# Prologue reordering: tile 0's query/key projection moved ahead of tile 1's attention tail, with tile 1's PSUM and SBUF scratch relocated and an early Exp table load

A Trainium2 kernel in raw Bass, reviewed for correctness before it was run.

## The reference

~~~python
import numpy as np
import jax
import jax.numpy as jnp
def _softmax(x, axis=-1):
    return jax.nn.softmax(x, axis=axis)
def _gelu(x):
    return jax.nn.gelu(x, approximate=True)
def _silu(x):
    return jax.nn.silu(x)
def _sigmoid(x):
    return jax.nn.sigmoid(x)
def _layernorm(x, axis=-1, eps=1e-05):
    m = jnp.mean(x, axis=axis, keepdims=True)
    v = jnp.var(x, axis=axis, keepdims=True)
    return (x - m) / jnp.sqrt(v + eps)
def _scatter_add(tgt, idx, src, axis=0):
    return tgt.at[idx].add(src)
def _segment_sum(src, seg, n):
    return jax.ops.segment_sum(src, seg, n)
kernel_name = 'mk_xattn_ffn_d1_seqx_r8_ef2634'
def setup_inputs(seed: int=0):
    np.random.seed(seed)
    _w = jnp.asarray
    def _rec_inputs():
        import jax
        import jax.numpy as jnp
        _rk = jax.random.key(seed)
        x = -0.0005207 + 1.001 * jax.random.normal(jax.random.fold_in(_rk, 1), (16, 64, 128), jnp.float32)
        _lenS = 64 - jax.random.randint(jax.random.fold_in(_rk, 7), (16,), 0, max(1, 64 // 4) + 1, jnp.int32)
        _lenS2 = 64 - jax.random.randint(jax.random.fold_in(_rk, 8), (16,), 0, max(1, 64 // 4) + 1, jnp.int32)
        _ctx_1024P = jax.random.normal(jax.random.fold_in(_rk, 11), (16, 16, 128), jnp.float32)
        _ctx_1024c = jax.random.dirichlet(jax.random.fold_in(_rk, 511), 0.3 * jnp.ones((16,), jnp.float32), (16, 64))
        _ctx_1024t = jnp.einsum('bsk,bkd->bsd', _ctx_1024c, _ctx_1024P)
        _ctx_1024t = _ctx_1024t * jax.lax.rsqrt(jnp.mean(jnp.square(_ctx_1024t)) + 1e-12) * 0.953939
        ctx_1024 = -1.52775e-05 + 0.999936 * (_ctx_1024t + 0.3 * jax.random.normal(jax.random.fold_in(_rk, 611), (16, 64, 128), jnp.float32))
        _validS = jnp.arange(64)[None, :] < _lenS[:, None]
        _validS2 = jnp.arange(64)[None, :] < _lenS2[:, None]
        _causal = jnp.tril(jnp.ones((64, 64), dtype=bool))
        mask_BxS2_ik0 = jnp.where(jnp.broadcast_to(_validS2[:, :], (16, 64)), 0, 1).astype(jnp.int32)
        return (x, ctx_1024, mask_BxS2_ik0)
    x, ctx_1024, mask_BxS2_ik0 = _rec_inputs()
    def _L0_xattn_setup():
        import jax, jax.numpy as jnp
        import numpy as np
        DIM = 128
        HEADS = 16
        HEAD_DIM = DIM // HEADS
        SCALE = HEAD_DIM ** (-0.5)
        MASK_FILL = -1000000000.0
        def layer_norm(x, gamma, beta, eps=1e-05):
            mu = jnp.mean(x, axis=-1, keepdims=True)
            var = jnp.var(x, axis=-1, keepdims=True)
            return (x - mu) * jax.lax.rsqrt(var + eps) * gamma + beta
        key = jax.random.key(seed)
        ks = jax.random.split(key, 10)
        B, N1, N2, C = (8, 32, 512, DIM)
        s = C ** (-0.5)
        return {'x': jax.random.normal(ks[0], (B, N1, C), jnp.float32), 'kv': jax.random.normal(ks[1], (B, N2, C), jnp.float32), 'padding_mask': jax.random.randint(ks[2], (B, N2), 0, 2, jnp.int32), 'w_q': jax.random.normal(ks[3], (C, C), jnp.float32) * s, 'w_kv': jax.random.normal(ks[4], (C, 2 * C), jnp.float32) * s, 'w_proj': jax.random.normal(ks[5], (C, C), jnp.float32) * s, 'b_proj': jnp.zeros((C,), jnp.float32), 'g_x': jnp.ones((C,), jnp.float32), 'b_x': jnp.zeros((C,), jnp.float32), 'g_kv': jnp.ones((C,), jnp.float32), 'b_kv': jnp.zeros((C,), jnp.float32)}
    _L0_xattn_all = _L0_xattn_setup()
    _L0_xattn_in = {k: v for k, v in _L0_xattn_all.items() if k in ('w_q', 'w_kv', 'w_proj', 'b_proj', 'g_x', 'b_x', 'g_kv', 'b_kv')}
    del _L0_xattn_all
    def _L0_ffn_setup():
        import jax, jax.numpy as jnp
        import numpy as np
        D, H, P, E, K, F = (128, 16, 64, 8, 2, 512)
        B, S = (2, 256)
        NROT = 32
        BASE = 10000.0
        EPS = 1e-05
        def _ln(x, g, b):
            m = jnp.mean(x, -1, keepdims=True)
            v = jnp.mean(jnp.square(x - m), -1, keepdims=True)
            return (x - m) * jax.lax.rsqrt(v + EPS) * g + b
        def _rope(x):
            xr, xp = (x[..., :NROT], x[..., NROT:])
            half = NROT // 2
            inv = BASE ** (-jnp.arange(half, dtype=jnp.float32) / half)
            ang = jnp.arange(x.shape[2], dtype=jnp.float32)[:, None] * inv[None, :]
            cos, sin = (jnp.cos(ang), jnp.sin(ang))
            x1, x2 = (xr[..., :half], xr[..., half:])
            xr = jnp.concatenate([x1 * cos - x2 * sin, x1 * sin + x2 * cos], -1)
            return jnp.concatenate([xr, xp], -1)
        def _gate(x, Wsel):
            s = jax.nn.sigmoid(jnp.einsum('bsd,hed->bhse', x, Wsel))
            _, idx = jax.lax.top_k(s, K)
            mask = jax.nn.one_hot(idx, E, dtype=s.dtype).sum(-2)
            return s * mask
        def _moe_attn(x, Wq, Wk, Wv, Wo, Wsel_v, Wsel_o):
            q = _rope(jnp.einsum('bsd,hdp->bhsp', x, Wq))
            k = _rope(jnp.einsum('bsd,hdp->bhsp', x, Wk))
            gv = _gate(x, Wsel_v)
            v = jnp.einsum('bsd,bhse,hedp->bhsp', x, gv, Wv)
            att = jax.nn.softmax(jnp.einsum('bhsp,bhtp->bhst', q, k) / np.sqrt(P), axis=-1)
            o = jnp.einsum('bhst,bhtp->bhsp', att, v)
            go = _gate(x, Wsel_o)
            return jnp.einsum('bhsp,bhse,hepd->bsd', o, go, Wo)
        key = jax.random.key(seed)
        ks = jax.random.split(key, 10)
        f = lambda k, sh: jax.random.normal(k, sh, jnp.float32) * 0.02
        return dict(src=jax.random.normal(ks[0], (B, S, D), jnp.float32), Wq=f(ks[1], (H, D, P)), Wk=f(ks[2], (H, D, P)), Wv=f(ks[3], (H, E, D, P)), Wo=f(ks[4], (H, E, P, D)), Wsel_v=f(ks[5], (H, E, D)), Wsel_o=f(ks[6], (H, E, D)), ln1_g=jnp.ones(D, jnp.float32), ln1_b=jnp.zeros(D, jnp.float32), ln2_g=jnp.ones(D, jnp.float32), ln2_b=jnp.zeros(D, jnp.float32), W1=f(ks[7], (D, F)), b1=jnp.zeros(F, jnp.float32), W2=f(ks[8], (F, D)), b2=jnp.zeros(D, jnp.float32))
    _L0_ffn_all = _L0_ffn_setup()
    _L0_ffn_in = {k: v for k, v in _L0_ffn_all.items() if k in ('Wq', 'Wk', 'Wv', 'Wo', 'Wsel_v', 'Wsel_o', 'ln1_g', 'ln1_b', 'ln2_g', 'ln2_b', 'W1', 'b1', 'W2', 'b2')}
    del _L0_ffn_all
    return {'x': x, 'ctx_1024': ctx_1024, 'mask_BxS2_ik0': mask_BxS2_ik0, 'L0_xattn_w_q': _L0_xattn_in['w_q'], 'L0_xattn_w_kv': _L0_xattn_in['w_kv'], 'L0_xattn_w_proj': _L0_xattn_in['w_proj'], 'L0_xattn_b_proj': _L0_xattn_in['b_proj'], 'L0_xattn_g_x': _L0_xattn_in['g_x'], 'L0_xattn_b_x': _L0_xattn_in['b_x'], 'L0_xattn_g_kv': _L0_xattn_in['g_kv'], 'L0_xattn_b_kv': _L0_xattn_in['b_kv'], 'L0_ffn_Wq': _L0_ffn_in['Wq'], 'L0_ffn_Wk': _L0_ffn_in['Wk'], 'L0_ffn_Wv': _L0_ffn_in['Wv'], 'L0_ffn_Wo': _L0_ffn_in['Wo'], 'L0_ffn_Wsel_v': _L0_ffn_in['Wsel_v'], 'L0_ffn_Wsel_o': _L0_ffn_in['Wsel_o'], 'L0_ffn_ln1_g': _L0_ffn_in['ln1_g'], 'L0_ffn_ln1_b': _L0_ffn_in['ln1_b'], 'L0_ffn_ln2_g': _L0_ffn_in['ln2_g'], 'L0_ffn_ln2_b': _L0_ffn_in['ln2_b'], 'L0_ffn_W1': _L0_ffn_in['W1'], 'L0_ffn_b1': _L0_ffn_in['b1'], 'L0_ffn_W2': _L0_ffn_in['W2'], 'L0_ffn_b2': _L0_ffn_in['b2']}
def reference(x, ctx_1024, mask_BxS2_ik0, L0_xattn_w_q, L0_xattn_w_kv, L0_xattn_w_proj, L0_xattn_b_proj, L0_xattn_g_x, L0_xattn_b_x, L0_xattn_g_kv, L0_xattn_b_kv, L0_ffn_Wq, L0_ffn_Wk, L0_ffn_Wv, L0_ffn_Wo, L0_ffn_Wsel_v, L0_ffn_Wsel_o, L0_ffn_ln1_g, L0_ffn_ln1_b, L0_ffn_ln2_g, L0_ffn_ln2_b, L0_ffn_W1, L0_ffn_b1, L0_ffn_W2, L0_ffn_b2):
    import jax
    import jax.numpy as jnp
    def _L0_xattn_ref(x, kv, padding_mask, w_q, w_kv, w_proj, b_proj, g_x, b_x, g_kv, b_kv):
        import jax, jax.numpy as jnp
        import numpy as np
        DIM = 128
        HEADS = 16
        HEAD_DIM = DIM // HEADS
        SCALE = HEAD_DIM ** (-0.5)
        MASK_FILL = -1000000000.0
        def layer_norm(x, gamma, beta, eps=1e-05):
            mu = jnp.mean(x, axis=-1, keepdims=True)
            var = jnp.var(x, axis=-1, keepdims=True)
            return (x - mu) * jax.lax.rsqrt(var + eps) * gamma + beta
        B, N1, C = x.shape
        N2 = kv.shape[1]
        xn = layer_norm(x, g_x, b_x)
        kvn = layer_norm(kv, g_kv, b_kv)
        q = (xn @ w_q).reshape(B, N1, HEADS, HEAD_DIM).transpose(0, 2, 1, 3)
        kv_proj = (kvn @ w_kv).reshape(B, N2, 2, HEADS, HEAD_DIM).transpose(2, 0, 3, 1, 4)
        k, v = (kv_proj[0], kv_proj[1])
        attn = jnp.einsum('bhqd,bhkd->bhqk', q, k) * SCALE
        mask = padding_mask[:, None, None, :]
        attn = jnp.where(mask == 0, MASK_FILL, attn)
        attn = jax.nn.softmax(attn, axis=-1)
        out = jnp.einsum('bhqk,bhkd->bhqd', attn, v)
        out = out.transpose(0, 2, 1, 3).reshape(B, N1, C)
        return out @ w_proj + b_proj
    def _L0_ffn_ref(src, Wq, Wk, Wv, Wo, Wsel_v, Wsel_o, ln1_g, ln1_b, ln2_g, ln2_b, W1, b1, W2, b2):
        import jax, jax.numpy as jnp
        import numpy as np
        D, H, P, E, K, F = (128, 16, 64, 8, 2, 512)
        B, S = (2, 256)
        NROT = 32
        BASE = 10000.0
        EPS = 1e-05
        def _ln(x, g, b):
            m = jnp.mean(x, -1, keepdims=True)
            v = jnp.mean(jnp.square(x - m), -1, keepdims=True)
            return (x - m) * jax.lax.rsqrt(v + EPS) * g + b
        def _rope(x):
            xr, xp = (x[..., :NROT], x[..., NROT:])
            half = NROT // 2
            inv = BASE ** (-jnp.arange(half, dtype=jnp.float32) / half)
            ang = jnp.arange(x.shape[2], dtype=jnp.float32)[:, None] * inv[None, :]
            cos, sin = (jnp.cos(ang), jnp.sin(ang))
            x1, x2 = (xr[..., :half], xr[..., half:])
            xr = jnp.concatenate([x1 * cos - x2 * sin, x1 * sin + x2 * cos], -1)
            return jnp.concatenate([xr, xp], -1)
        def _gate(x, Wsel):
            s = jax.nn.sigmoid(jnp.einsum('bsd,hed->bhse', x, Wsel))
            _, idx = jax.lax.top_k(s, K)
            mask = jax.nn.one_hot(idx, E, dtype=s.dtype).sum(-2)
            return s * mask
        def _moe_attn(x, Wq, Wk, Wv, Wo, Wsel_v, Wsel_o):
            q = _rope(jnp.einsum('bsd,hdp->bhsp', x, Wq))
            k = _rope(jnp.einsum('bsd,hdp->bhsp', x, Wk))
            gv = _gate(x, Wsel_v)
            v = jnp.einsum('bsd,bhse,hedp->bhsp', x, gv, Wv)
            att = jax.nn.softmax(jnp.einsum('bhsp,bhtp->bhst', q, k) / np.sqrt(P), axis=-1)
            o = jnp.einsum('bhst,bhtp->bhsp', att, v)
            go = _gate(x, Wsel_o)
            return jnp.einsum('bhsp,bhse,hepd->bsd', o, go, Wo)
        src2 = _moe_attn(src, Wq, Wk, Wv, Wo, Wsel_v, Wsel_o)
        src = src + src2
        src = _ln(src, ln1_g, ln1_b)
        src2 = jax.nn.relu(src @ W1 + b1) @ W2 + b2
        src = src + src2
        return _ln(src, ln2_g, ln2_b)
    x = x + _L0_xattn_ref(_layernorm(x, axis=-1), ctx_1024, mask_BxS2_ik0, L0_xattn_w_q, L0_xattn_w_kv, L0_xattn_w_proj, L0_xattn_b_proj, L0_xattn_g_x, L0_xattn_b_x, L0_xattn_g_kv, L0_xattn_b_kv)
    x = x + _L0_ffn_ref(_layernorm(x, axis=-1), L0_ffn_Wq, L0_ffn_Wk, L0_ffn_Wv, L0_ffn_Wo, L0_ffn_Wsel_v, L0_ffn_Wsel_o, L0_ffn_ln1_g, L0_ffn_ln1_b, L0_ffn_ln2_g, L0_ffn_ln2_b, L0_ffn_W1, L0_ffn_b1, L0_ffn_W2, L0_ffn_b2)
    return x
_drawn_inputs = setup_inputs
def setup_inputs(seed=0):
    import zlib
    import numpy as np
    out = dict(_drawn_inputs(seed))
    spreads = {'L0_xattn_b_proj': (0.0, 0.1),
     'L0_xattn_g_x': (1.0, 0.2),
     'L0_xattn_b_x': (0.0, 0.295),
     'L0_xattn_g_kv': (1.0, 0.2),
     'L0_xattn_b_kv': (0.0, 0.1),
     'L0_ffn_ln1_g': (1.0, 0.2),
     'L0_ffn_ln1_b': (0.0, 0.1),
     'L0_ffn_ln2_g': (1.0, 0.2),
     'L0_ffn_ln2_b': (0.0, 0.1),
     'L0_ffn_b1': (0.0, 0.629),
     'L0_ffn_b2': (0.0, 0.1)}
    factors = {'L0_ffn_Wq': 8.0,
     'L0_ffn_Wk': 8.0,
     'L0_ffn_Wv': 3.541,
     'L0_ffn_Wo': 3.506,
     'L0_ffn_Wsel_v': 5.36,
     'L0_ffn_Wsel_o': 4.065}
    for name, (base, spread) in spreads.items():
        noise = np.random.default_rng([zlib.crc32(name.encode()), seed]).standard_normal(out[name].shape)
        drawn = base * np.exp(spread * noise) if base else spread * noise
        out[name] = jnp.asarray(drawn.astype(out[name].dtype))
    for name, factor in factors.items():
        out[name] = (out[name] * factor).astype(out[name].dtype)
    return out
~~~

## The kernel before

This version passed the check below.

Parts that the change does not touch are left out, as marked.

~~~python
from contextlib import ExitStack
import numpy as np
import concourse.bass as bass
from concourse import mybir
F32 = mybir.dt.float32
F32R = mybir.dt.float32r
BF16 = mybir.dt.bfloat16
I32 = mybir.dt.int32
ALU = mybir.AluOpType
ACT = mybir.ActivationFunctionType
AX_X = mybir.AxisListType.X
P = 128
BATCH, SEQ, DIM = 16, 64, 128
TILES = BATCH * SEQ // P
XH, XD = 16, 8
H, HD, E = 16, 64, 8
HP = H // 2
NROT, HALF_ROT = 32, 16
FF = 512
HALVES, HTOK = 2, 512
HT = HTOK // P
QUARTERS, QTOK = 4, 256
QT = QTOK // P
QUADS = H // 4
SPLITS = 3
EPS = 1e-5
FILL = 1e9
BIG = 1e30
C_ID, C_BLK, C_COS, C_SIN, C_RANK, C_END = 0, 128, 132, 164, 196, 204
# ... lines 30 to 55 left out
class Count:
    def __init__(self, sem, per, first=0):
        self.sem, self.per, self.first = sem, per, first
    def at(self, i, k=None):
        return i * self.per + (self.per if k is None else k) + self.first
class QuarterCount:
    def __init__(self, shared, last, per):
        self.shared, self.last, self.per = shared, last, per
    def of(self, n):
        return self.last if n == QUARTERS - 1 else self.shared
    def at(self, n, k=None):
        before = 0 if n == QUARTERS - 1 else n * self.per
        return self.of(n), before + (self.per if k is None else k)
class Room:
    def __init__(self, hat, nT, kT, v, qd, p, mx, att, rc, o, oT, X, X0, X1):
        self.hat, self.nT, self.kT, self.v, self.qd, self.p, self.mx = hat, nT, kT, v, qd, p, mx
        self.att, self.rc, self.o, self.oT, self.X, self.X0, self.X1 = att, rc, o, oT, X, X0, X1
def build(nc, x, ctx_in, mask, w_q, w_kv, w_proj, b_proj, g_x, b_x, g_kv, b_kv, Wq, Wk, Wv, Wo,
          Wsel_v, Wsel_o, ln1_g, ln1_b, ln2_g, ln2_b, W1, b1, W2, b2, const, const_sel, const_fill, const_idb, out):
    st = ExitStack()
    with st:
        def sb(name, shape, dt=F32):
            return st.enter_context(nc.sbuf_tensor(name, shape, dt))
        def sem(name, per=1, first=0):
            return Count(st.enter_context(nc.semaphore(name)), per, first)
        def quarter_sem(name, per=1):
            return QuarterCount(st.enter_context(nc.semaphore(name)), st.enter_context(nc.semaphore(name + "_last")), per)
        cst = sb("cst", [P, C_END])
        ident = cst[:, C_ID:C_ID + P]
        head_block = cst[:, C_BLK:C_BLK + 4]
        cos_t, sin_t = cst[:, C_COS:C_COS + NROT], cst[:, C_SIN:C_SIN + NROT]
        rank_t = cst[:, C_RANK:C_RANK + E]
        identb = sb("identb", [P, P], BF16)
        fill_row = sb("fill_row", [SPLITS, P], BF16)
        masked = sb("masked", [SPLITS, TILES, P], BF16)
        wq_sb = sb("wq_sb", [P, DIM])
        wkv_sb = sb("wkv_sb", [P, 2 * DIM])
        wproj_sb = sb("wproj_sb", [P, DIM])
        Wq_sb = sb("Wq_sb", [P, H, HD])
        Wk_sb = sb("Wk_sb", [P, H, HD])
        wsel_sb = sb("wsel_sb", [P, 2 * H * E])
        cols = sb("cols", [P, 16])
        COL = {n: cols[:, k:k + 1] for k, n in enumerate(
            ["g_x", "b_x", "g_kv", "b_kv", "ln1_g", "ln1_b", "b2"])}
        b1_sb = cols[:, 8:12]
        rows = sb("rows", [P, 3, DIM])
        powers = sb("powers", [P, 2 * TILES])
        eps_t = sb("eps_t", [P, 2 * TILES])
        x_all = sb("x_all", [P, TILES, DIM])
        c_all = sb("c_all", [P, TILES, DIM])
        src_all, x2_all = c_all, x_all
        keep_k = sb("keep_k", [P, TILES, P], BF16)
        oT_all = sb("oT_all", [P, HP, TILES * P])
        wv_raw = oT_all[:, :, :].rearrange("p a (b n) -> p (a b) n", b=2)
        goT_all = sb("goT_all", [P, QUADS, TILES * P], BF16)
        x_bn = sb("x_bn", [P, 2, TILES, 6])
        x_mv = sb("x_mv", [P, 2, TILES, 2])
        x_ve = sb("x_ve", [P, 2, TILES])
        x_r = sb("x_r", [P, 2, TILES])
        x_hat = sb("x_hat", [P, 2, DIM])
        x_nT = sb("x_nT", [P, 2, P])
        x_kT = sb("x_kT", [P, P])
        x_v = sb("x_v", [P, XH, XD + 1])
        x_qd = sb("x_qd", [P, 2, 2, 2, SEQ])
        x_p = sb("x_p", [P, XH, SEQ])
        x_mx = sb("x_mx", [P, XH])
        x_att = sb("x_att", [P, XH, P])
        x_rc = sb("x_rc", [P, XH])
        x_o = sb("x_o", [P, XH, XD])
        x_oT = sb("x_oT", [P, P])
        f_bn = sb("f_bn", [P, 6])
# ... lines 127 to 155 left out
        with ExitStack() as phase_1:
            def sb_1(name, shape, dt=F32):
                return phase_1.enter_context(nc.sbuf_tensor(name, shape, dt))
            wv_hi = sb_1("wv_hi", [P, H, E * HD], F32R)
            wv_lo = sb_1("wv_lo", [P, H, E * HD], F32R)
            qk = sb_1("qk", [P, 2 * H, HD])
            kT = sb_1("kT", [P, HP, P])
            p_f = sb_1("p_f", [P, H, SEQ])
        with ExitStack() as arrival:
            big_w = arrival.enter_context(nc.sbuf_tensor("big_w", [P, H, E * HD], F32))
# ... lines 166 to 168 left out
        g_lo = sb("g_lo", [P, 4, HTOK], F32R)
        rot_c = kT[:].rearrange("p k t -> p (k t)").rearrange("p (h n) -> p h n", n=NROT)
        rot_s = p_f[:].rearrange("p h s -> p (h s)").rearrange("p (h n) -> p h n", n=NROT)
        o_sb = x_p
        gy_flat = gy[:].rearrange("p k e n -> p (k e n)")
        mask_k = gy_flat[:, 0:TILES * P].bitcast(I32).rearrange("p (t s) -> p t s", t=TILES)
        wsel_raw = gy_flat[:, TILES * P:TILES * P + 2 * DIM].rearrange("p (a d) -> p a d", a=2)
        sel = x_att[:, 0:8, :].rearrange("p h s -> p (h s)").bitcast(BF16).rearrange("p (a m) -> p a m", m=P)
        W1_sb = x_att[:, 8:12, :].rearrange("p h s -> p (h s)")
        W2_sb = x_att[:, 12:16, :]
        ps = st.enter_context(nc.psum_tensor("ps", [P, 8, 512], F32))
        Y = [ps[:, 0, :], ps[:, 1, :]]
        A = ps[:, 2:4, :].rearrange("p a b -> p (a b)")
        T = ps[:, 4:6, :].rearrange("p a b -> p (a b)")
        X = ps[:, 6:8, :].rearrange("p a b -> p (a b)")
        X0, X1 = ps[:, 6, :], ps[:, 7, :]
        room = Room(hat=x_hat, nT=x_nT, kT=x_kT, v=x_v, qd=x_qd, p=x_p, mx=x_mx, att=x_att, rc=x_rc,
                    o=x_o, oT=x_oT, X=X, X0=X0, X1=X1)
        spare = qk[:].rearrange("p h n -> p (h n)")
        beside_room = Room(
            hat=spare[:, 0:2 * P].rearrange("p (a d) -> p a d", a=2),
            nT=spare[:, 2 * P:4 * P].rearrange("p (a d) -> p a d", a=2),
            kT=spare[:, 4 * P:5 * P], oT=spare[:, 5 * P:6 * P],
            o=spare[:, 6 * P:7 * P].rearrange("p (h d) -> p h d", d=XD),
            qd=spare[:, 8 * P:12 * P].rearrange("p (b a h s) -> p b a h s", b=2, a=2, h=2),
            v=v[:, :, HD - XD:HD + 1], p=p_f, mx=f_mx, att=att, rc=f_rc,
            X=T, X0=ps[:, 4, :], X1=ps[:, 5, :])
        def at_room(j):
            return beside_room if isinstance(j, int) and j == 1 else room
        loads = {n: sem("ld_" + n) for n in
                 ["const", "sel", "x", "ctx", "mask", "vec", "xw", "qk", "wsel", "ff", "idb"]}
        ld_wv = [sem(f"ld_wv{k}") for k in range(4)]
        ld_wo = [sem(f"ld_wo{k}") for k in range(4)]
        wv_rounded, wv_split, wv_split_dve = sem("wv_rounded"), sem("wv_split"), sem("wv_split_dve")
        ready_w, set_dve, set_pool, set_t = sem("ready_w"), sem("set_dve"), sem("set_pool"), sem("set_t")
        HEAD_TILES = 2
        xs_bn, xs_mv, xs_r, xs_hat = sem("xs_bn"), sem("xs_mv"), sem("xs_r", 7), sem("xs_hat", 2)
        xs_tp, xs_n, xs_proj = sem("xs_tp"), sem("xs_n", 2), sem("xs_proj")
        xs_qk, xs_sa, xs_s = sem("xs_qk", 3), sem("xs_sa", 2), sem("xs_s")
        xs_mx, xs_sub, xs_e, xs_pt = sem("xs_mx"), sem("xs_sub"), sem("xs_e"), sem("xs_pt")
        xs_att, xs_pv, xs_rc, xs_o = sem("xs_att", 2), sem("xs_pv"), sem("xs_rc"), sem("xs_o")
        xs_ot, xs_otc, xs_pj, xs_x2 = sem("xs_ot"), sem("xs_otc"), sem("xs_pj"), sem("xs_x2")
        xs_b = sem("xs_b")
        fs_bn, fs_mv, fs_r, fs_src = sem("fs_bn"), sem("fs_mv"), sem("fs_r", 2), sem("fs_src", 2)
# ... lines 213 to 222 left out
        STEPS = HP * E
        VEC_LOADS, FF_LOADS = 5, 11
        p_res, p_bc, p_gm, p_fin = sem("p_res"), sem("p_bc", STEPS), sem("p_gm", STEPS), sem("p_fin", STEPS)
        wo_rounded, wo_split, p_hi = sem("wo_rounded"), sem("wo_split"), sem("p_hi", STEPS)
        WO_PIECES = H // 2
        AHEAD = 4
# ... lines 229 to 243 left out
        block = st.enter_context(nc.Block())
        def first(i):
            return isinstance(i, int) and i == 0
        x_tok = x.rearrange("(t b) s d -> (b s) t d", b=2)
# ... lines 248 to 256 left out
        BC = [ps[:, 1, :], ps[:, 6, :], ps[:, 7, :]]
# ... lines 258 to 268 left out
        def _(sp):
# ... lines 270 to 284 left out
            row(0, b_proj, "vec")
            sp.dma_start(wsel_raw[:, 0, :], Wsel_v.rearrange("h e d -> (h e) d")).then_inc(loads["wsel"].sem, 16)
            sp.dma_start(wsel_raw[:, 1, :], Wsel_o.rearrange("h e d -> (h e) d")).then_inc(loads["wsel"].sem, 16)
            sp.dma_start(Wq_sb[:], Wq.rearrange("h d p -> d h p")).then_inc(loads["qk"].sem, 16)
            sp.dma_start(Wk_sb[:], Wk.rearrange("h d p -> d h p")).then_inc(loads["qk"].sem, 16)
            for k in range(4):
                for h in range(4 * k, 4 * k + 4):
# ... lines 292 to 316 left out
        def _(pe):
            def x_transpose(j):
                r = at_room(j)
                pe.wait_ge(xs_hat.sem, xs_hat.at(j))
                pe.transpose(r.X0[:, 0:P], r.hat[:, 0, :], ident)
                pe.transpose(r.X0[:, P:2 * P], r.hat[:, 1, :], ident).then_inc(xs_tp.sem, 1)
            def x_project(j):
                r = at_room(j)
# ... lines 325 to 329 left out
            def x_scores(j, half):
# ... lines 331 to 344 left out
                if half == 0:
# ... lines 346 to 352 left out
                    four_heads(2).then_inc(xs_sa.sem, 1)
                else:
                    pe.wait_ge(xs_sa.sem, xs_sa.at(j, 2))
                    four_heads(1)
                    four_heads(3).then_inc(xs_s.sem, 1)
            def x_ptrans(j):
                r = at_room(j)
                pe.wait_ge(xs_e.sem, xs_e.at(j))
                for k in range(8):
                    mm = pe.transpose(r.X[:, P * k:P * k + P], r.p[:, 2 * k:2 * k + 2, :].rearrange(
                        "p h s -> p (h s)"), ident)
                mm.then_inc(xs_pt.sem, 1)
            def x_values(j, half):
# ... lines 366 to 368 left out
                for h in range(XH // 2 * half, XH // 2 * (half + 1)):
                    mm = pe.matmul(r.X0[:, (XD + 1) * h:(XD + 1) * (h + 1)], r.att[:, h, :], r.v[:, h, :],
                                   start=True, stop=True)
                if half == 1:
                    mm.then_inc(xs_pv.sem, 1)
            def x_otrans(j):
                r = at_room(j)
                pe.wait_ge(xs_o.sem, xs_o.at(j))
                pe.transpose(r.X1[:, 0:P], r.o[:, :, :].rearrange("p h d -> p (h d)"), ident).then_inc(xs_ot.sem, 1)
            def x_out(j):
                r = at_room(j)
                pe.wait_ge(xs_otc.sem, xs_otc.at(j))
                pe.matmul(r.X1[:, P:2 * P], r.oT[:], wproj_sb[:], start=True, stop=True).then_inc(xs_pj.sem, 1)
            def g_transpose(g):
                pe.wait_ge(fs_src.sem, fs_src.at(g))
                pe.transpose(X1[:, 3 * P:4 * P], src_s[:], ident).then_inc(g_tp.sem, 1)
            def g_logits(g):
                pe.wait_ge(g_srcT.sem, g_srcT.at(g))
                pe.matmul(X1[:, P:3 * P], srcT_next[:], wsel_sb[:], start=True, stop=True).then_inc(g_g.sem, 1)
            def f_project(i):
                pe.wait_ge(f_srcT.sem, f_srcT.at(i, 1))
                if first(i):
                    pe.wait_ge(xs_x2.sem, xs_x2.at(1))
                else:
                    pe.wait_ge(f_att.sem, f_att.at(i, 0))
                    pe.wait_ge(f_sub.sem, f_sub.at(i, 0))
                for w, dst, done in ((Wq_sb, T, f_q), (Wk_sb, A, f_k)):
                    for c in range(2):
                        mm = pe.matmul(dst[:, 512 * c:512 * c + 512], srcT[:],
                                       w[:, 8 * c:8 * c + 8, :].rearrange("p h s -> p (h s)"),
                                       start=True, stop=True)
                    mm.then_inc(done.sem, 1)
            def f_value(i, h):
                if h < 2 and not first(i):
                    pe.wait_ge(f_vg.sem, f_vg.at(i, h - 1))
                if h >= 2:
                    pe.wait_ge(f_vg.sem, f_vg.at(i, h - 1))
                if h == 0:
                    pe.wait_ge(f_low.sem, f_low.at(i))
                    if first(i):
                        pe.wait_ge(wv_split.sem, 3)
                        pe.wait_ge(wv_split_dve.sem, 5)
                pe.matmul(Y[h % 2], srcT_hi[:], wv_hi[:, h, :], start=True, stop=False)
                pe.matmul(Y[h % 2], srcT_hi[:], wv_lo[:, h, :], start=False, stop=False)
                pe.matmul(Y[h % 2], srcT_lo[:], wv_hi[:, h, :], start=False, stop=True).then_inc(f_y.sem, 1)
            def f_turn(i, half, dst, done):
                pe.wait_ge(f_ra.sem, f_ra.at(i, 2 * half + 2))
                for k in range(8):
                    mm = pe.transpose(dst[:, P * k:P * k + P],
                                      qk[:, H * half + 2 * k:H * half + 2 * k + 2, :].rearrange(
                                          "p h s -> p (h s)"), ident)
                mm.then_inc(done.sem, 1)
            def f_qtrans(i):
                if not first(i):
                    pe.wait_ge(f_on.sem, f_on.at(i, 0))
                f_turn(i, 0, A, f_qt)
            def f_ktrans(i):
                if not first(i):
                    pe.wait_ge(f_otev.sem, f_otev.at(i, 0))
                f_turn(i, 1, T, f_kt)
            def f_scores(i, half):
# ... lines 430 to 432 left out
                for k in range(HP // 2 * half, HP // 2 * (half + 1)):
                    for b in range(2):
                        at = SEQ * (2 * k + b)
                        mm = pe.matmul(A[:, at:at + SEQ], q_bd[:, k, b].rearrange("p h s -> p (h s)"),
                                       kT[:, k, SEQ * b:SEQ * b + SEQ], start=True, stop=True)
                if half == 1:
                    mm.then_inc(f_s.sem, 1)
            def f_ptrans(i):
                pe.wait_ge(f_e.sem, f_e.at(i))
                for k in range(8):
                    mm = pe.transpose(T[:, P * k:P * k + P], p_f[:, 2 * k:2 * k + 2, :].rearrange(
                        "p h s -> p (h s)"), ident)
                mm.then_inc(f_pt.sem, 1)
            def f_gtrans(i):
                pe.wait_ge(f_go.sem, f_go.at(i))
                if not (isinstance(i, int) and i == TILES - 1):
                    pe.wait_ge(g_lg.sem, g_lg.at(i + 1))
                x1 = X1.bitcast(BF16)
                for q in range(QUADS):
                    mm = pe.transpose(x1[:, P * (q + 2):P * (q + 3)],
                                      go3[:, q].rearrange("p h s e -> p (h s e)"), identb[:])
                mm.then_inc(f_gt.sem, 1)
            def d_values(i, half):
                if half == 0:
                    pe.wait_ge(f_att.sem, f_att.at(i))
                    pe.wait_ge(f_es.sem, f_es.at(i))
                    if not (isinstance(i, int) and i == TILES - 1):
                        pe.wait_ge(f_qkev.sem, f_qkev.at(i + 1))
                for h in range(H // 2 * half, H // 2 * (half + 1)):
                    mm = pe.matmul(ps[:, 2 + h // 7, (HD + 1) * (h % 7):(HD + 1) * (h % 7 + 1)],
                                   att[:, h, :], v[:, h, :], start=True, stop=True)
                if half == 1:
                    mm.then_inc(f_pv.sem, 1)
            def d_otrans(i):
                pe.wait_ge(f_on.sem, f_on.at(i))
                for k in range(HP):
                    mm = pe.transpose(T[:, P * k:P * k + P],
                                      o_sb[:, 2 * k:2 * k + 2, :].rearrange("p h s -> p (h s)"), ident)
                mm.then_inc(f_ot.sem, 1)
            def tile(i, d, g, x):
                f_project(i)
                beside = {
                    0: [(x_transpose, x)], 1: [(d_values, d, 0)], 2: [(g_transpose, g), (d_values, d, 1)],
                    3: [(g_logits, g), (x_project, x)], 4: [(f_gtrans, i), (d_otrans, d)],
                    5: [(x_scores, x, 0)], 6: [(x_scores, x, 1)], 7: [(f_qtrans, i)], 8: [(f_ktrans, i)],
                    9: [(x_ptrans, x)], 10: [(f_scores, i, 0)], 11: [(f_scores, i, 1)], 12: [(x_values, x, 0)],
                    13: [(x_values, x, 1)], 14: [(f_ptrans, i), (x_otrans, x)], 15: [(x_out, x)],
                }
                for h in range(H):
                    f_value(i, h)
                    for step, t, *half in beside.get(h, ()):
                        if t is not None:
                            step(t, *half)
            pe.wait_ge(loads["const"].sem, 32)
            pe.wait_ge(loads["xw"].sem, 48)
            x_transpose(0)
            x_transpose(1)
            x_project(0)
            x_project(1)
            x_scores(0, 0)
            x_scores(0, 1)
            x_scores(1, 0)
            x_ptrans(0)
            x_scores(1, 1)
            x_values(0, 0)
            x_values(0, 1)
            x_otrans(0)
            x_ptrans(1)
            x_out(0)
            pe.wait_ge(loads["wsel"].sem, 32)
            pe.transpose(Y[0][:, 0:P], wsel_raw[:, 0, :], ident)
            pe.transpose(Y[0][:, P:2 * P], wsel_raw[:, 1, :], ident).then_inc(set_t.sem, 1)
            g_transpose(0)
            pe.wait_ge(ready_w.sem, 1)
            g_logits(0)
            x_values(1, 0)
            x_values(1, 1)
            x_otrans(1)
            x_out(1)
            pe.wait_ge(loads["qk"].sem, 32)
            pe.wait_ge(loads["idb"].sem, 16)
            tile(0, None, 1, 2)
            with pe.Fori(1, TILES - 2) as i:
                tile(i, i - 1, i + 1, i + 2)
            tile(TILES - 2, TILES - 3, TILES - 1, None)
            tile(TILES - 1, TILES - 2, None, None)
            def spread(hf, s):
                if s >= 3:
                    pe.wait_ge(p_gm.sem, p_gm.at(hf, s - 2))
                pe.matmul(BC[s % 3], sel[:, s % 16, :], goT_all[:, s // 16, hf * HTOK:(hf + 1) * HTOK],
                          start=True, stop=True).then_inc(p_bc.sem, 1)
            def experts(hf, beside):
                pe.wait_ge(p_res.sem, p_res.at(hf))
                for t in range(HT):
                    pe.matmul(acc[hf][:, P * t:P * t + P], z2_t[:, t, :], ident, start=(t == 0), stop=False,
                              skip_group_check=True)
                for s in range(AHEAD):
                    spread(hf, s)
                for s in range(STEPS):
                    if s + AHEAD < STEPS:
                        spread(hf, s + AHEAD)
                    if hf == 0 and s % (STEPS // WO_PIECES) == 0:
                        pe.wait_ge(wo_split.sem, s // (STEPS // WO_PIECES) + 1)
                    hi, lo = [w[:, s // E, s % E, :] for w in wo_part]
# ... lines 537 to 544 left out
            def turn_back(src, ready, n, done):
                pe.wait_ge(*ready.at(n))
                for t in range(QT):
                    mm = pe.transpose(tail_banks(n)[0][:, P * t:P * t + P], src[:, P * t:P * t + P], ident)
                mm.then_inc(done.of(n), 1)
            def tail_rows(n):
                if n > 0:
                    pe.wait_ge(*u_g.at(n - 1 if n < QUARTERS - 1 else n - 2))
                turn_back(r1T[:, columns(n)], t_acc, n, t_rt)
            def tail_columns(n):
# ... lines 555 to 581 left out
            for pair in zip(tail(2), tail(3)):
                for step in pair:
                    step()
        @block.scalar
        def _(act):
            def on_diagonal(src, dst, done):
                for b in range(2):
                    act.activation(dst[64 * b:64 * b + 64, :, 64 * b:64 * b + 64],
                                   src[64 * b:64 * b + 64, :].rearrange("p (h s) -> p h s", s=SEQ),
                                   ACT.Copy).then_inc(done.sem, 1)
            def x_norm(j):
                r = at_room(j)
                act.wait_ge(xs_tp.sem, xs_tp.at(j))
                act.activation(r.nT[:, 0, :], r.X0[:, 0:P], ACT.Identity, bias=COL["b_x"],
                               scale=COL["g_x"]).then_inc(xs_n.sem, 1)
                act.activation(r.nT[:, 1, :], r.X0[:, P:2 * P], ACT.Identity, bias=COL["b_kv"],
                               scale=COL["g_kv"]).then_inc(xs_n.sem, 1)
            def x_exp(j):
                r = at_room(j)
                act.wait_ge(xs_sub.sem, xs_sub.at(j))
                act.activation(r.p[:], r.p[:], ACT.Exp).then_inc(xs_e.sem, 1)
            def x_att_copy(j):
                r = at_room(j)
                act.wait_ge(xs_pt.sem, xs_pt.at(j))
                on_diagonal(r.X, r.att, xs_att)
            def x_ot_copy(j):
                r = at_room(j)
                act.wait_ge(xs_ot.sem, xs_ot.at(j))
                act.activation(r.oT[:], r.X1[:, 0:P], ACT.Copy).then_inc(xs_otc.sem, 1)
            def g_src(g):
                if not first(g):
                    act.wait_ge(f_low.sem, f_low.at(g, 0))
                act.wait_ge(g_tp.sem, g_tp.at(g))
                act.activation(srcT_next[:], X1[:, 3 * P:4 * P], ACT.Copy).then_inc(g_srcT.sem, 1)
            def g_logit(g):
                act.wait_ge(g_g.sem, g_g.at(g))
                act.activation(lg_e[:].rearrange("p h e -> p (h e)"), X1[:, P:3 * P], ACT.Exp,
                               scale=-1.0).then_inc(g_lg.sem, 1)
            def f_take(i):
                if not first(i):
                    act.wait_ge(f_y.sem, f_y.at(i, 0))
                act.activation(srcT[:], srcT_next[:], ACT.Copy).then_inc(f_srcT.sem, 1)
                act.activation(srcT_hi[:], srcT_next[:], ACT.Copy).then_inc(f_srcT.sem, 1)
                act.wait_ge(g_gate.sem, g_gate.at(i))
                if not first(i):
                    act.wait_ge(f_vg.sem, f_vg.at(i, 0))
                    act.wait_ge(f_go.sem, f_go.at(i, 0))
                act.activation(gate[:], gate_next[:], ACT.Copy).then_inc(f_gate.sem, 1)
            def f_q_out(i):
                act.wait_ge(f_q.sem, f_q.at(i))
                act.activation(qk[:, 0:H, :].rearrange("p h s -> p (h s)"), T, ACT.Copy).then_inc(f_qkev.sem, 1)
            def f_k_out(i):
                act.wait_ge(f_k.sem, f_k.at(i))
                act.activation(qk[:, H:2 * H, :].rearrange("p h s -> p (h s)"), A, ACT.Copy).then_inc(f_qkev.sem, 1)
            def f_q_copy(i):
                act.wait_ge(f_qt.sem, f_qt.at(i))
                for a in range(2):
                    act.activation(q_bd[64 * a:64 * a + 64, :, :, a, :],
                                   A[64 * a:64 * a + 64, :].rearrange("p (k b s) -> p k b s", k=HP, b=2),
                                   ACT.Copy).then_inc(f_qb.sem, 1)
            def f_k_copy(i):
                act.wait_ge(f_kt.sem, f_kt.at(i))
                act.activation(kT[:].rearrange("p k s -> p (k s)"), T, ACT.Copy).then_inc(f_kb.sem, 1)
            def f_exps(i):
                act.wait_ge(f_sub.sem, f_sub.at(i))
                act.activation(p_f[:], p_f[:], ACT.Exp, scale=float(HD) ** -0.5).then_inc(f_e.sem, 1)
            def f_att_copy(i):
                act.wait_ge(f_pt.sem, f_pt.at(i))
                on_diagonal(T, att, f_att)
            def f_gt_copy(i):
                act.wait_ge(f_gt.sem, f_gt.at(i))
                act.activation(goT_all[:, :, bass.ds(i * P, P)],
                               X1.bitcast(BF16)[:, 2 * P:(QUADS + 2) * P].rearrange("p (q t) -> p q t", q=QUADS),
                               ACT.Copy).then_inc(f_got.sem, 1)
            def d_ot_copy(i):
                act.wait_ge(f_ot.sem, f_ot.at(i))
                act.activation(oT_all[:, :, bass.ds(i * P, P)], T.rearrange("p (h t) -> p h t", h=HP),
                               ACT.Copy).then_inc(f_otev.sem, 1)
            def round_wo(k):
                act.wait_ge(ld_wo[k // 2].sem, 64)
                act.activation(wo_hi[:, 2 * k:2 * k + 2, :], big_w[:, 2 * k:2 * k + 2, :], ACT.Copy).then_inc(
                    wo_rounded.sem, 1)
            def round_wo_first(_):
                round_wo(0)
                round_wo(1)
            def last_only(i):
                return i if isinstance(i, int) and i == TILES - 1 else None
            def tile(i, d, g, x):
                f_take(i)
                for step, t in ((f_q_out, i), (f_k_out, i), (x_norm, x), (g_src, g), (g_logit, g), (f_gt_copy, i),
                                (d_ot_copy, d), (f_q_copy, i), (x_exp, x), (f_k_copy, i), (x_att_copy, x),
                                (f_exps, i), (round_wo_first, last_only(i)), (f_att_copy, i), (x_ot_copy, x)):
                    if t is not None:
                        step(t)
            act.wait_ge(loads["vec"].sem, 16 * VEC_LOADS)
            act.wait_ge(set_pool.sem, 1)
            def round_wv(lo, hi):
                for k in range(lo, hi):
                    act.wait_ge(ld_wv[k // 2].sem, 64)
                    act.activation(wv_hi[:, 2 * k:2 * k + 2, :], wv_raw[:, 2 * k:2 * k + 2, :],
                                   ACT.Copy).then_inc(wv_rounded.sem, 1)
            x_norm(0)
            x_norm(1)
            x_exp(0)
            x_att_copy(0)
            round_wv(0, 2)
            x_exp(1)
            round_wv(2, 5)
            x_ot_copy(0)
            x_att_copy(1)
            act.wait_ge(set_t.sem, 1)
            act.activation(wsel_sb[:], Y[0][:, 0:2 * P], ACT.Copy).then_inc(ready_w.sem, 1)
            round_wv(5, 6)
            g_src(0)
            g_logit(0)
            round_wv(6, 8)
            x_ot_copy(1)
            tile(0, None, 1, 2)
            with act.Fori(1, TILES - 2) as i:
                tile(i, i - 1, i + 1, i + 2)
            tile(TILES - 2, TILES - 3, TILES - 1, None)
            tile(TILES - 1, TILES - 2, None, None)
            round_wo(2)
            round_wo(3)
            def experts(hf, beside):
                for s in range(STEPS):
                    act.wait_ge(p_gm.sem, p_gm.at(hf, s + 1))
                    if s >= 4:
                        act.wait_ge(p_fin.sem, p_fin.at(hf, s - 3))
                    act.activation(g_hi[:, s % 4, :], g_ring[s % 4], ACT.Copy).then_inc(p_hi.sem, 1)
                    if s in beside:
                        beside[s]()
            def tail_take(n):
                act.wait_ge(p_fin.sem, p_fin.at(n // 2))
                act.activation(r1T[:, columns(n)], acc[n // 2][:, columns(n)], ACT.Copy).then_inc(t_acc.of(n), 1)
            def tail_gain(n):
                act.wait_ge(*t_zt.at(n))
# ... lines 719 to 739 left out
        def _(dve):
# ... lines 741 to 758 left out
            def x_blocks(j):
# ... lines 760 to 762 left out
                dve.tensor_tensor(r.qd[:].rearrange("p b a h s -> p b (a h) s"), q.broadcast_to([P, 2, 4, SEQ]),
                                  head_block.rearrange("p (o h q) -> p o h q", o=1, q=1).broadcast_to([P, 2, 4, SEQ]),
                                  ALU.mult).then_inc(xs_qk.sem, 1)
                dve.tensor_tensor(r.kT[:], r.X0[:, 3 * P:4 * P], keep_k[:, j, :], ALU.mult).then_inc(xs_qk.sem, 1)
                dve.tensor_scalar(r.v[:, :, 0:XD], r.X0[:, 0:P].rearrange("p (h d) -> p h d", d=XD), 1.0, None,
                                  ALU.mult).then_inc(xs_qk.sem, 1)
# ... lines 769 to 776 left out
            def x_divide(j):
                r = at_room(j)
                dve.wait_ge(xs_pv.sem, xs_pv.at(j))
                o = r.X0[:, 0:XH * (XD + 1)].rearrange("p (h d) -> p h d", h=XH)
                dve.reciprocal(r.rc[:], o[:, :, XD]).then_inc(xs_rc.sem, 1)
                dve.wait_ge(xs_rc.sem, xs_rc.at(j))
                dve.tensor_tensor(r.o[:], o[:, :, 0:XD], r.rc[:].unsqueeze(2).broadcast_to([P, XH, XD]),
                                  ALU.mult).then_inc(xs_o.sem, 1)
            def x_end(j):
                r = at_room(j)
                dve.wait_ge(xs_b.sem, xs_b.at(j))
                dve.wait_ge(xs_pj.sem, xs_pj.at(j))
                dve.tensor_tensor(x2_s[:], r.X1[:, P:2 * P], x2_s[:], ALU.add).then_inc(xs_x2.sem, 1)
                dve.wait_ge(xs_x2.sem, xs_x2.at(j))
                dve.bn_stats(f_bn[:], x2_s[:]).then_inc(fs_bn.sem, 1)
                dve.wait_ge(fs_bn.sem, fs_bn.at(j))
# ... lines 793 to 887 left out
            def tile(i, d, g, x):
# ... lines 889 to 901 left out
                for h in range(H):
                    f_gate_value(i, h)
                    for step, t in beside.get(h, ()):
                        if t is not None:
                            step(t)
                    for _ in range(steps.get(h, 0)):
                        if top2:
                            top2.pop(0)()
                assert not top2
            def wv_low(k):
                dve.wait_ge(wv_rounded.sem, k + 1)
                dve.tensor_tensor(wv_lo[:, 2 * k:2 * k + 2, :], wv_raw[:, 2 * k:2 * k + 2, :],
# ... lines 914 to 924 left out
            dve.wait_ge(set_dve.sem, 2)
            dve.wait_ge(set_pool.sem, 1)
            x_blocks(0)
            x_blocks(1)
            x_stats(HEAD_TILES, TILES)
            dve.wait_ge(loads["vec"].sem, 16 * VEC_LOADS)
            x_bias(0)
            x_soft(0)
            x_soft(1)
            for k in range(3):
                wv_low(k)
            x_divide(0)
            x_end(0)
            x_src(0)
            x_bias(1)
            wv_low(3)
            for step in g_top2(0, None):
                step()
            x_divide(1)
            x_end(1)
            wv_low(7)
            dve.wait_ge(xs_r.sem, xs_r.at(1))
            tile(0, None, 1, 2)
            with dve.Fori(1, TILES - 2) as i:
                tile(i, i - 1, i + 1, i + 2)
            tile(TILES - 2, TILES - 3, TILES - 1, None)
            tile(TILES - 1, TILES - 2, None, None)
            def wo_low(k):
                dve.wait_ge(wo_rounded.sem, k + 1)
                dve.tensor_tensor(wo_lo[:, 2 * k:2 * k + 2, :], big_w[:, 2 * k:2 * k + 2, :],
                                  wo_hi[:, 2 * k:2 * k + 2, :].bitcast(F32), ALU.subtract).then_inc(wo_split.sem, 1)
            def tail_stats(n, k, ready, bn, mv):
                dve.wait_ge(*ready.at(n))
                for t in range(QT):
                    dve.bn_stats(tail_bn[:, k, n, t, :], tail_banks(n)[0][:, P * t:P * t + P]).then_inc(bn.of(n), 1)
                dve.wait_ge(*bn.at(n))
# ... lines 961 to 1025 left out
        def _(pool):
# ... lines 1027 to 1040 left out
            def f_rstd(j):
                pool.wait_ge(fs_mv.sem, fs_mv.at(j))
                pool.tensor_tensor(f_ve[:, 0:1], f_mv[:, 1:2], eps_t[:, 0:1], ALU.add).then_inc(fs_r.sem, 1)
                pool.wait_ge(fs_r.sem, fs_r.at(j, 1))
                pool.tensor_tensor(f_ve[:, 1:2], f_ve[:, 0:1], powers[:, 0:1], ALU.pow).then_inc(fs_r.sem, 1)
            def g_gates(g):
                pool.wait_ge(g_top.sem, g_top.at(g))
# ... lines 1048 to 1053 left out
            def f_rot_add(i, half):
                h, a = HALF_ROT, slice(H * half, H * half + H)
                pool.wait_ge(f_rot.sem, f_rot.at(i, 2 * half + 2))
                pool.tensor_tensor(qk[:, a, 0:h], rot_c[:, a, 0:h], rot_s[:, a, h:2 * h], ALU.add).then_inc(f_ra.sem, 1)
                pool.tensor_tensor(qk[:, a, h:2 * h], rot_c[:, a, h:2 * h], rot_s[:, a, 0:h],
                                   ALU.add).then_inc(f_ra.sem, 1)
# ... lines 1060 to 1085 left out
            pool.memset(q_bd[:], 0.0)
            pool.memset(go3[:], 0.0).then_inc(set_pool.sem, 1)
            pool.wait_ge(set_pool.sem, 1)
            x_rstd(0, 0, HEAD_TILES)
            x_rstd(1, HEAD_TILES, TILES)
            def wv_low(k):
                pool.wait_ge(wv_rounded.sem, k + 1)
                pool.tensor_tensor(wv_lo[:, 2 * k:2 * k + 2, :], wv_raw[:, 2 * k:2 * k + 2, :],
# ... lines 1094 to 1125 left out
_INS = ["x", "ctx_1024", "mask_BxS2_ik0", "L0_xattn_w_q", "L0_xattn_w_kv", "L0_xattn_w_proj", "L0_xattn_b_proj",
# ... lines 1127 to 1129 left out
def kernel(**inputs):
# ... lines 1131 to 1141 left out
    for name, a in data.items():
        arrays[f"in_{name}"] = a
        args.append(nc.dram_tensor(f"in_{name}", a.shape, mybir.dt.from_np(a.dtype), kind="ExternalInput").ap())
    args.append(nc.dram_tensor("out_0", (BATCH, SEQ, DIM), F32, kind="ExternalOutput").ap())
# ... lines 1146 to 1149 left out
~~~

## The change

The change starts tile 0's FFN query/key projection while tile 1's cross-attention is still finishing, so that TensorE and ScalarE have less idle time before the main loop. To free banks 4–5 and the `qk` buffer, tile 1's side room moves to PSUM banks 0–1, its `o`/`oT` move into `kT`, and the selector transposes move to `T`. `f_take` is split so that the source copies can run early while the gate copy stays late. A dummy Exp on `warm_up` pulls the activation table load forward.

~~~diff
--- before.py
+++ after.py
@@ -99,8 +99,9 @@
             ["g_x", "b_x", "g_kv", "b_kv", "ln1_g", "ln1_b", "b2"])}
         b1_sb = cols[:, 8:12]
         rows = sb("rows", [P, 3, DIM])
         powers = sb("powers", [P, 2 * TILES])
+        warm_up = sb("warm_up", [P, 1])
         eps_t = sb("eps_t", [P, 2 * TILES])
         x_all = sb("x_all", [P, TILES, DIM])
         c_all = sb("c_all", [P, TILES, DIM])
         src_all, x2_all = c_all, x_all
@@ -187,13 +188,12 @@
         spare = qk[:].rearrange("p h n -> p (h n)")
         beside_room = Room(
             hat=spare[:, 0:2 * P].rearrange("p (a d) -> p a d", a=2),
             nT=spare[:, 2 * P:4 * P].rearrange("p (a d) -> p a d", a=2),
-            kT=spare[:, 4 * P:5 * P], oT=spare[:, 5 * P:6 * P],
-            o=spare[:, 6 * P:7 * P].rearrange("p (h d) -> p h d", d=XD),
+            kT=spare[:, 4 * P:5 * P], oT=kT[:, 0, :], o=kT[:, 1, :].rearrange("p (h d) -> p h d", d=XD),
             qd=spare[:, 8 * P:12 * P].rearrange("p (b a h s) -> p b a h s", b=2, a=2, h=2),
             v=v[:, :, HD - XD:HD + 1], p=p_f, mx=f_mx, att=att, rc=f_rc,
-            X=T, X0=ps[:, 4, :], X1=ps[:, 5, :])
+            X=ps[:, 0:2, :].rearrange("p a b -> p (a b)"), X0=ps[:, 0, :], X1=ps[:, 1, :])
         def at_room(j):
             return beside_room if isinstance(j, int) and j == 1 else room
         loads = {n: sem("ld_" + n) for n in
                  ["const", "sel", "x", "ctx", "mask", "vec", "xw", "qk", "wsel", "ff", "idb"]}
@@ -386,11 +386,9 @@
                 pe.wait_ge(g_srcT.sem, g_srcT.at(g))
                 pe.matmul(X1[:, P:3 * P], srcT_next[:], wsel_sb[:], start=True, stop=True).then_inc(g_g.sem, 1)
             def f_project(i):
                 pe.wait_ge(f_srcT.sem, f_srcT.at(i, 1))
-                if first(i):
-                    pe.wait_ge(xs_x2.sem, xs_x2.at(1))
-                else:
+                if not first(i):
                     pe.wait_ge(f_att.sem, f_att.at(i, 0))
                     pe.wait_ge(f_sub.sem, f_sub.at(i, 0))
                 for w, dst, done in ((Wq_sb, T, f_q), (Wk_sb, A, f_k)):
                     for c in range(2):
@@ -405,8 +403,9 @@
                     pe.wait_ge(f_vg.sem, f_vg.at(i, h - 1))
                 if h == 0:
                     pe.wait_ge(f_low.sem, f_low.at(i))
                     if first(i):
+                        pe.wait_ge(xs_x2.sem, xs_x2.at(1))
                         pe.wait_ge(wv_split.sem, 3)
                         pe.wait_ge(wv_split_dve.sem, 5)
                 pe.matmul(Y[h % 2], srcT_hi[:], wv_hi[:, h, :], start=True, stop=False)
                 pe.matmul(Y[h % 2], srcT_hi[:], wv_lo[:, h, :], start=False, stop=False)
@@ -469,9 +468,10 @@
                     mm = pe.transpose(T[:, P * k:P * k + P],
                                       o_sb[:, 2 * k:2 * k + 2, :].rearrange("p h s -> p (h s)"), ident)
                 mm.then_inc(f_ot.sem, 1)
             def tile(i, d, g, x):
-                f_project(i)
+                if not first(i):
+                    f_project(i)
                 beside = {
                     0: [(x_transpose, x)], 1: [(d_values, d, 0)], 2: [(g_transpose, g), (d_values, d, 1)],
                     3: [(g_logits, g), (x_project, x)], 4: [(f_gtrans, i), (d_otrans, d)],
                     5: [(x_scores, x, 0)], 6: [(x_scores, x, 1)], 7: [(f_qtrans, i)], 8: [(f_ktrans, i)],
@@ -499,18 +499,19 @@
             x_otrans(0)
             x_ptrans(1)
             x_out(0)
             pe.wait_ge(loads["wsel"].sem, 32)
-            pe.transpose(Y[0][:, 0:P], wsel_raw[:, 0, :], ident)
-            pe.transpose(Y[0][:, P:2 * P], wsel_raw[:, 1, :], ident).then_inc(set_t.sem, 1)
+            pe.transpose(T[:, 0:P], wsel_raw[:, 0, :], ident)
+            pe.transpose(T[:, P:2 * P], wsel_raw[:, 1, :], ident).then_inc(set_t.sem, 1)
             g_transpose(0)
             pe.wait_ge(ready_w.sem, 1)
             g_logits(0)
+            pe.wait_ge(loads["qk"].sem, 32)
+            f_project(0)
             x_values(1, 0)
             x_values(1, 1)
             x_otrans(1)
             x_out(1)
-            pe.wait_ge(loads["qk"].sem, 32)
             pe.wait_ge(loads["idb"].sem, 16)
             tile(0, None, 1, 2)
             with pe.Fori(1, TILES - 2) as i:
                 tile(i, i - 1, i + 1, i + 2)
@@ -616,13 +617,14 @@
             def g_logit(g):
                 act.wait_ge(g_g.sem, g_g.at(g))
                 act.activation(lg_e[:].rearrange("p h e -> p (h e)"), X1[:, P:3 * P], ACT.Exp,
                                scale=-1.0).then_inc(g_lg.sem, 1)
-            def f_take(i):
+            def f_take_src(i):
                 if not first(i):
                     act.wait_ge(f_y.sem, f_y.at(i, 0))
                 act.activation(srcT[:], srcT_next[:], ACT.Copy).then_inc(f_srcT.sem, 1)
                 act.activation(srcT_hi[:], srcT_next[:], ACT.Copy).then_inc(f_srcT.sem, 1)
+            def f_take_gates(i):
                 act.wait_ge(g_gate.sem, g_gate.at(i))
                 if not first(i):
                     act.wait_ge(f_vg.sem, f_vg.at(i, 0))
                     act.wait_ge(f_go.sem, f_go.at(i, 0))
@@ -666,16 +668,19 @@
                 round_wo(1)
             def last_only(i):
                 return i if isinstance(i, int) and i == TILES - 1 else None
             def tile(i, d, g, x):
-                f_take(i)
+                if not first(i):
+                    f_take_src(i)
+                    f_take_gates(i)
                 for step, t in ((f_q_out, i), (f_k_out, i), (x_norm, x), (g_src, g), (g_logit, g), (f_gt_copy, i),
                                 (d_ot_copy, d), (f_q_copy, i), (x_exp, x), (f_k_copy, i), (x_att_copy, x),
                                 (f_exps, i), (round_wo_first, last_only(i)), (f_att_copy, i), (x_ot_copy, x)):
-                    if t is not None:
+                    if t is not None and not (first(i) and step in (f_q_out, f_k_out)):
                         step(t)
+            act.wait_ge(set_pool.sem, 1)
+            act.activation(warm_up[:], powers[:, 0:1], ACT.Exp)
             act.wait_ge(loads["vec"].sem, 16 * VEC_LOADS)
-            act.wait_ge(set_pool.sem, 1)
             def round_wv(lo, hi):
                 for k in range(lo, hi):
                     act.wait_ge(ld_wv[k // 2].sem, 64)
                     act.activation(wv_hi[:, 2 * k:2 * k + 2, :], wv_raw[:, 2 * k:2 * k + 2, :],
@@ -689,14 +694,18 @@
             round_wv(2, 5)
             x_ot_copy(0)
             x_att_copy(1)
             act.wait_ge(set_t.sem, 1)
-            act.activation(wsel_sb[:], Y[0][:, 0:2 * P], ACT.Copy).then_inc(ready_w.sem, 1)
+            act.activation(wsel_sb[:], T[:, 0:2 * P], ACT.Copy).then_inc(ready_w.sem, 1)
             round_wv(5, 6)
             g_src(0)
+            f_take_src(0)
             g_logit(0)
             round_wv(6, 8)
+            f_q_out(0)
+            f_k_out(0)
             x_ot_copy(1)
+            f_take_gates(0)
             tile(0, None, 1, 2)
             with act.Fori(1, TILES - 2) as i:
                 tile(i, i - 1, i + 1, i + 2)
             tile(TILES - 2, TILES - 3, TILES - 1, None)
@@ -939,11 +948,11 @@
             x_bias(1)
             wv_low(3)
             for step in g_top2(0, None):
                 step()
+            wv_low(7)
             x_divide(1)
             x_end(1)
-            wv_low(7)
             dve.wait_ge(xs_r.sem, xs_r.at(1))
             tile(0, None, 1, 2)
             with dve.Fori(1, TILES - 2) as i:
                 tile(i, i - 1, i + 1, i + 2)
~~~

## The check

The check is the build for the chip, then a run in the instruction-level simulator with its race detector on. The run must end, and the outputs must be finite and agree with the reference within bounds. The ways it can end:

A. it passes
B. a data race: two accesses to the same memory (SBUF, PSUM or DRAM) that nothing orders, a PSUM bank conflict among them
C. a semaphore race: a wait that different increments can meet, or an increment or clear that is not ordered with a wait and can change what the wait sees
D. deadlock or hang: instructions wait on each other for ever, whether the build finds the cycle, the simulator stops, or the run times out
E. NaN or inf turns up in an output or on the way
F. wrong values: finite, but they differ from the reference by more than the check allows
G. a read of memory that was never written or still holds another tile's data, or an access out of bounds
H. the build refuses the kernel: no space, an operand or instruction that the hardware rules do not allow, or a check of the builder such as low-precision accumulation
I. the chip stops the program with an error

## The review, before the run

**ScalarE `srcT_next` (least trusted).** The new prologue runs `g_src(0)`, `f_take_src(0)`, `g_logit(0)` on ScalarE.
- `g_src(0)` writes `srcT_next[:]` and increments `g_srcT`.
- `f_take_src(0)` then issues `act.activation(srcT[:], srcT_next[:], ACT.Copy)` and the `srcT_hi` copy. For tile 0 its only wait is skipped by `if not first(i)`. ScalarE never waits on `g_srcT`.

Before the change, `g_logit(0)` stood between the two. Its `act.wait_ge(g_g.sem, ...)` is met only after TensorE's `g_logits(0)`, which itself waits on `g_srcT`. That loop through TensorE proved the write complete. In later tiles `g_logit` still precedes `f_take_src(i)`, so only the prologue loses the edge.

Program order on ScalarE does not prove the earlier write complete. The Trainium skill ("VectorE: DVE Perf Modes") reports stale same-engine reads without a semaphore, including a ScalarE accumulator output consumed by the next op. This kernel follows that rule elsewhere: `dve.wait_ge(xs_rc.sem, ...)` after its own reciprocal, `dve.wait_ge(xs_x2.sem, ...)` before `bn_stats`, and `pool.wait_ge(fs_r.sem, fs_r.at(j, 1))`. Apart from `srcT_next` in this prologue, no ScalarE read-after-write in the code shown goes without such an edge. This one is an unordered read-after-write over the whole [128,128] tile.

**Banks 4–5 (`T`).** Selector transposes write bank 4, and ScalarE reads it after `set_t`. TensorE waits on `ready_w` before `g_logits(0)` and hence before `f_project(0)` overwrites it. Safe.

**Banks 2–3 (`A`).** `f_project(0)` is the first prologue writer visible. `f_k_out(0)` drains it before ScalarE's `x_ot_copy(1)`, long before `f_qtrans(0)`. Safe.

**Banks 0–1.** Tile 1's scores, transposes, values and output now live here. The first `f_value(0, 0)` waits `xs_x2.at(1)` = 2, which `x_end(1)` reaches after the last read of bank 1. `x_divide(1)` read bank 0 earlier on VectorE. The old `Y[0]` selector use is gone. Safe.

**`qk` / `spare`.** `f_q_out(0)` overwrites columns 0–1023 (tile 1's `hat`, `nT`, `kT`). `f_k_out(0)` overwrites 1024–2047 (`qd` at 1024–1535). All are last read by TensorE up to `x_scores(1, 1)`, which precedes `f_project(0)` in TensorE's stream; `f_q` and `f_k` carry that to ScalarE. `o` and `oT`, which live longer, were moved out. Safe.

**`kT` as `o`/`oT`, aliased by `rot_c`.** If VectorE writes the rotation, its stream has `x_end(1)` before `tile(0)`, and `xs_pj` proves both buffers read. The rotation body is not shown; a Pool-side writer would be a second race. `rot_s` on `p_f` is safe because `x_ptrans(1)` precedes `f_project(0)`.

**Deadlock.**
- `f_project(0)` needs `f_take_src(0)`, then `g_src(0)`, `g_transpose(0)` and `x_src(0)`. None of these depends on a step behind `f_project(0)` in TensorE's stream.
- `wv_low(7)` needs `wv_rounded` = 8, from `round_wv(6, 8)`, which sits before `f_q_out(0)`.
- `x_ot_copy(1)` needs `x_divide(1)`, which needs `x_values(1)` after `f_project(0)`. No cycle.
- `f_take_gates(0)` needs `g_top2(0)`, which does not depend on it.

**Counts.** `f_srcT`, `f_qkev`, `f_q`, `f_k` and `f_gate` still get the same increments for tile 0, because `tile` skips the moved steps. VectorE still supplies five `wv_split_dve` increments (0, 1, 2, 3, 7). `loads["qk"]` reaches 32 before the weights are read.

**`warm_up`.** It reads `powers` after `set_pool`. Pool's own wait on `set_pool` before `x_rstd` suggests Pool fills `powers` first. The output is never read. Shapes and dtypes match.

**Numerics.** The arithmetic is unchanged; any wrong value would come from the stale `srcT_next` read.

A 0.09, B 0.84, C 0.01, D 0.02, E 0.01, F 0.01, G 0.01, H 0.01, I 0.00

Forecast: B.

## The result

The version failed with a data race.

~~~text
RaceCondition: Single-core race (core 0)
READ(srcT_next) without proper synchronization with prior op WRITE(srcT_next) which is Activation instruction #20, but this READ is only synchronized with Activation instructions through #15.
Prior Instruction I-2132 : ACT Activation wait:S[g_tp]>=1 out=[dt.float32@srcT_next_set:[[128, 128], [1, 128]]] in=[dt.float32@ps_set+3968:[[4096, 128], [1, 128]], 0, 1, 0] func=ActivationFunctionType.Copy  update:S[g_srcT]++1
Current Instruction I-2133 : ACT Activation out=[dt.float32@srcT_set:[[128, 128], [1, 128]]] in=[dt.float32@srcT_next_set:[[128, 128], [1, 128]], 0, 1, 0] func=ActivationFunctionType.Copy  update:S[f_srcT]++1
~~~

## The repair

A later version passed the same check. Against the failing version:

~~~diff
--- before.py
+++ after.py
@@ -613,18 +613,19 @@
                 if not first(g):
                     act.wait_ge(f_low.sem, f_low.at(g, 0))
                 act.wait_ge(g_tp.sem, g_tp.at(g))
                 act.activation(srcT_next[:], X1[:, 3 * P:4 * P], ACT.Copy).then_inc(g_srcT.sem, 1)
             def g_logit(g):
                 act.wait_ge(g_g.sem, g_g.at(g))
                 act.activation(lg_e[:].rearrange("p h e -> p (h e)"), X1[:, P:3 * P], ACT.Exp,
                                scale=-1.0).then_inc(g_lg.sem, 1)
             def f_take_src(i):
+                act.wait_ge(g_srcT.sem, g_srcT.at(i))
                 if not first(i):
                     act.wait_ge(f_y.sem, f_y.at(i, 0))
                 act.activation(srcT[:], srcT_next[:], ACT.Copy).then_inc(f_srcT.sem, 1)
                 act.activation(srcT_hi[:], srcT_next[:], ACT.Copy).then_inc(f_srcT.sem, 1)
             def f_take_gates(i):
                 act.wait_ge(g_gate.sem, g_gate.at(i))
                 if not first(i):
                     act.wait_ge(f_vg.sem, f_vg.at(i, 0))
                     act.wait_ge(f_go.sem, f_go.at(i, 0))
~~~

## Why

**The fault.** The new ScalarE prologue contains `g_src(0)`, then `f_take_src(0)`, then `g_logit(0)`. `g_src(0)` ends with the write `act.activation(srcT_next[:], X1[:, 3 * P:4 * P], ACT.Copy).then_inc(g_srcT.sem, 1)`. The next instruction is `act.activation(srcT[:], srcT_next[:], ACT.Copy)`. For tile 0 the only wait in `f_take_src` is skipped by `if not first(i)`. No ScalarE wait therefore stands between the write and the read. The tool's two instructions show this: I-2132 waits on `g_tp` and increments `g_srcT`, and I-2133 carries no wait.

**The numbers in the message.** Counting ScalarE's activations from one:

- `warm_up` is 1, and the two `x_norm` calls are 2 to 5.
- `x_exp(0)` is 6, `x_att_copy(0)` is 7 and 8, and `round_wv(0, 2)` is 9 and 10.
- `x_exp(1)` is 11, and `round_wv(2, 5)` is 12 to 14.
- `x_ot_copy(0)` is 15, and `x_att_copy(1)` is 16 and 17.
- The `wsel_sb` copy is 18, `round_wv(5, 6)` is 19, and `g_src(0)` is 20.

So the unsynchronised write #20 is `g_src(0)`. The limit #15 is `x_ot_copy(0)`. TensorE's `x_out(0)` waits on `xs_otc`, and it precedes the selector transposes and `g_transpose(0)` in TensorE's stream. ScalarE's waits on `set_t` and `g_tp` therefore prove #15 complete. They prove nothing about #20, which `g_tp` releases.

**Why the earlier version passed.** There `f_take(0)` ran at the start of `tile(0, None, 1, 2)`, after `g_logit(0)`. `g_logit(0)` waits on `g_g`, which comes from TensorE's `g_logits(0)`, and that step first waits on `g_srcT`. The write was proved complete through TensorE. Moving the copies ahead of `g_logit(0)` removed this indirect edge. Tiles 1 and later still have it, because `g_logit(g)` for the next tile runs inside the tile before.

**The repair.** The single added line, `act.wait_ge(g_srcT.sem, g_srcT.at(i))`, waits directly on the increment attached to the write. `g_src` increments `g_srcT` once per tile, so `at(i)` should be i + 1 (the declaration is left out). When `f_take_src(i)` is reached, exactly `g_src(0)` to `g_src(i)` have been issued on ScalarE. The value can be met only once `g_src(i)` has completed, and the wait adds no cycle because that write comes earlier in the same stream.

The wait stands before both copies, so it also covers the `srcT_hi` read, which had the same gap. It adds the missing dependency rather than hiding it from the checker. For tiles 1 and later it is redundant.

Every other part of the change stayed as it was: the move to banks 0–1, `o` and `oT` in `kT`, the selector transposes in `T`, the early `f_project(0)` and the `warm_up` Exp. The repaired version passed, so none of these needed mending for this check.

**Not settled.** The message reports only this first race. The output values of the failing version are not shown.

## On a chip

Harm is possible: `srcT` could take stale elements of `srcT_next` and spoil tile 0's query and key projections. The Trainium skill, "VectorE: DVE Perf Modes", reports measured stale reads between unsynchronised consecutive instructions on VectorE, and for a ScalarE accumulator output used as the next `scale`. A plain ScalarE tile copy like this one is not among those measurements, so the size of the harm is not shown. The `srcT_hi` copy is unordered too, but the `srcT` copy stands between it and the write, and that page reports that one intervening VectorE op removed the stale reads it measured.

## The review in hindsight

The review named the fault and the letter. The deciding step was asking what had ordered `srcT_next` before the move. It followed `g_logit(0)` to `g_g`, then to TensorE's `g_logits(0)` and its wait on `g_srcT`, and saw that the new order places the read before that chain closes. It also saw correctly that only the prologue loses the edge.

It left one point open: the rotation that writes `rot_c` over `kT`, where it said "a Pool-side writer would be a second race". The repaired version keeps that alias and passed, so the check found no race there. The review's closings of the PSUM banks, the `qk` overwrite, the deadlock paths and the counts agree with that passing run.

## What to carry to other kernels

When an instruction is moved earlier within one engine's stream, list the waits it used to follow and ask which earlier writes and reads each of them proved complete, including those proved only through another engine. Program order on ScalarE or VectorE does not replace such a wait: the race detector rejected it here on ScalarE, and the Trainium skill reports measured stale same-engine reads, chiefly on VectorE. If the producing instruction already increments a semaphore on completion, a wait on that increment in front of the consumer restores the edge whatever stands between the two, provided that no other increment can meet the wait.
